# A change to a kernel

A Trainium2 kernel in raw Bass. Each change is traced through the code before it is run; then its result is given, and at the end why.

## The inputs

The reference program's inputs, by name, type and shape:

~~~text
x: float32 [50000, 128]
src: int32 [25000]
dst: int32 [25000]
edge_attr_128: float32 [25000, 128]
edge_weight: float32 [25000]
L0_gnn_lin_w: float32 [128, 128]
L0_gnn_att_src: float32 [1, 8, 16]
L0_gnn_att_dst: float32 [1, 8, 16]
L0_gnn_gat_bias: float32 [128]
L0_gnn_proj_w: float32 [128, 128]
L0_gnn_proj_b: float32 [128]
L0_gnn_ln_gamma: float32 [128]
L0_gnn_ln_beta: float32 [128]
L1_gnn_globals_g: float32 [1, 128]
L1_gnn_W_e_k: float32 [128, 128]
L1_gnn_W_e_b: float32 [128]
L1_gnn_eps: float32 [1, 1]
L1_gnn_W1: float32 [256, 512]
L1_gnn_b1: float32 [512]
L1_gnn_W2: float32 [512, 128]
L1_gnn_b2: float32 [128]
L2_gnn_factors: float32 [50000, 128]
L2_gnn_Wm: float32 [256, 128]
L2_gnn_bm: float32 [128]
L2_gnn_Wc: float32 [256, 128]
L2_gnn_bc: float32 [128]
L3_gnn_weight: float32 [128, 128]
L3_gnn_bias: float32 [1, 128]
L3_gnn_ln_gamma: float32 [128]
L3_gnn_ln_beta: float32 [128]
~~~

## The kernel

This version passes the check below. Parts that the changes do not touch are left out, as marked.

~~~python
import concourse.bass as bass
from concourse import mybir
from contextlib import ExitStack
F32, I32, BF16 = mybir.dt.float32, mybir.dt.int32, mybir.dt.bfloat16
ALU = mybir.AluOpType
ACT = mybir.ActivationFunctionType
P = 128
D = 128
N, E = 50000, 25000
HEADS, HD = 8, 16
HID = 512
SLOTS = 4
BLK = P * SLOTS
NBLK = 98
# ... lines 15 to 22 stand in the diff
LO = 256
LN_EPS = 1e-5
SKIP = 1.0e6
LOWEST = -3.0e38
class Tally:
    def __init__(self, eng, sem, per):
        self.eng, self.sem, self.per = eng, sem, per
    def begin(self, turn):
        self.base, self.n = turn * self.per, 0
    def inc(self, instruction):
        self.n += 1
        instruction.then_inc(self.sem, 1)
    def wait(self):
        self.eng.wait_ge(self.sem, self.base + self.n)
    def end(self):
        assert self.n == self.per, f"per must be {self.n}"
def tables(nc):
# ... lines 40 to 49 left out
def new_block(nc, ctx, sems):
    def zero():
        with nc.Block() as after:
            @after.gpsimd
            def _(pool):
                pool.dma_reset()
                for s in sems:
# ... lines 57 to 59 left out
def prepare(nc, a, w):
    with ExitStack() as c:
        loaded, folded, vec, step = (c.enter_context(nc.semaphore(n)) for n in
                                     ("w_loaded", "w_folded", "w_vec", "w_step"))
        ps = c.enter_context(nc.psum_tensor("w_ps", [P, 4, 512], F32))
        att = c.enter_context(nc.sbuf_tensor("w_att", [P, 2], F32))
# ... lines 66 to 84 left out
        def _(sp):
            for dst, src in loads:
                sp.dma_start(dst, src).then_inc(loaded, 16)
        @block.vector
        def _(dve):
            nc.vector.memset(w["eps"][:, :], LN_EPS)
            dve.wait_ge(loaded, 16 * len(loads))
            for k in range(2):
                nc.vector.tensor_scalar(attm[:, k * HEADS:(k + 1) * HEADS], w["hmask"][:, :], att[:, k:k + 1], None,
                                        ALU.mult).then_inc(vec, 1)
            nc.vector.tensor_scalar(w["eps1"][:, :], w["eps1"][:, :], 1.0, None, ALU.add).then_inc(step, 1)
# ... lines 96 to 98 left out
            nc.vector.tensor_tensor(w["b1"][:, :], ps[:, 2, 0:4], b1[:, :], ALU.add).then_inc(step, 1)
            dve.wait_ge(step, 2)
        @block.tensor
        def _(pe):
            pe.wait_ge(loaded, 16 * len(loads))
# ... lines 104 to 109 left out
def sort_edges(nc, a, w, t, which):
# ... lines 111 to 113 left out
    with ExitStack() as c:
        def sb(name, shape, dt=F32):
            return c.enter_context(nc.sbuf_tensor(f"s{which}_{name}", shape, dt))
        sems = []
        def sem(name):
            sems.append(c.enter_context(nc.semaphore(f"s{which}_{name}")))
            return sems[-1]
        srcc, dstc, keyi = sb("srcc", [P, TILES], I32), sb("dstc", [P, TILES], I32), sb("keyi", [P, 2, TILES], I32)
        rec = sb("rec", [P, TILES, 4])
# ... lines 123 to 136 left out
        loaded, vec, hots, counted, seeded, base_ok = (sem(n) for n in ("loaded", "vec", "hots", "counted", "seeded", "base"))
# ... lines 138 to 141 left out
        sems += sent
        block = new_block(nc, c, sems)
        @block.sync
        def _(sp):
            for dst, src in ((srcc[:, :], a["src_col"]), (dstc[:, :], a["dst_col"]), (rec[:, :, 2:4], a["rec_col"]),
                             (iota[:, :], a["iota"]), (iotap[:, :], a["iotap"]), (tri[:, :, :], a["tri"])):
                sp.dma_start(dst, src).then_inc(loaded, 16)
            sp.dma_start(out[EPAD:SROWS, :], a["sentinel"]).then_inc(loaded, 16)
            sp.sem_inc(rows_free, 1)
            with sp.Fori(0, STEPS) as i:
                sp.wait_ge(rows_free, i + 1)
                sp.dma_start(krow[:, :], row[:, bass.ds(i * BLK, BLK)].to_broadcast([P, BLK])).then_inc(rows_in, 16)
            sp.wait_ge(loaded, 16 * 7)
        @block.gpsimd
        def _(pool):
            limit = pool.to_reg(SROWS - 1)
            def scatter(g, u):
                pool.wait_ge(p4_ready, g + 1)
                pool.sem_inc(gate, 1)
                for j in range(SLOTS):
                    nc.gpsimd.indirect_dma_start(out, bass.IndirectOffsetOnAxis(ap=pos4[:, u, j:j + 1], axis=0),
                                                 rec4[:, u, j, :], None, bounds_check=limit,
                                                 oob_is_err=False).then_inc(sent[u], 16)
# ... lines 165 to 171 left out
        def _(dve):
            own = dve
            nc.vector.memset(zero[:, :], 0.0).then_inc(vec, 1)
            dve.wait_ge(loaded, 16 * 7)
            keys = dstc if which == "dst" else srcc
# ... lines 177 to 180 left out
            nc.vector.tensor_scalar(keyi[:, 1, :], keys[:, :], LO - 1, None, ALU.bitwise_and).then_inc(vec, 1)
# ... lines 182 to 193 left out
            dve.wait_ge(counted, SLOTS + TILES)
# ... lines 195 to 198 left out
            nc.vector.tensor_tensor(start[:, :, :], incl[:, :, :], cnt_ps[:, :, :], ALU.subtract).then_inc(vec, 1)
# ... lines 200 to 228 left out
            own.wait_ge(picked, TILES + 2)
# ... lines 230 to 233 left out
            def hand(g, u):
                nc.vector.tensor_copy(pos4[:, u, :], posi[:, bass.ds(g * SLOTS, SLOTS)])
                nc.vector.tensor_copy(rec4[:, u, :, :], rec[:, bass.ds(g * SLOTS, SLOTS), :]).then_inc(p4_ready, 1)
# ... lines 237 to 253 left out
        def _(pe):
# ... lines 255 to 274 left out
            nc.tensor.matmul(cnt_ps[:, :, :], w["ident"][:, :], start[:, :, :], start=True, stop=True).then_inc(seeded, 1)
            with pe.Fori(0, STEPS) as i:
                pe.wait_ge(hot_t, i + 1)
                for j in range(SLOTS):
# ... lines 279 to 284 left out
                    pe.wait_ge(hots, TILES + i * SLOTS + j + 1)
                    count_tile(j).then_inc(updated, 1)
AHEAD = 4
def done(eng, sem, g, before=0):
    eng.wait_ge(sem, g + (AHEAD + 1 - before))
def reused(eng, sem, value):
    if not (isinstance(value, int) and value == 0):
        eng.wait_ge(sem, value)
def pipelined(eng, stages, count, unroll):
    longest = max(lag for _, lag in stages)
    head = longest + unroll
    turns = (count - head) // unroll
    def step(tau, i):
        for stage, lag in stages:
            at = tau - lag
            if i is None:
                if 0 <= at < count:
                    stage(at, at // unroll, at % unroll)
            else:
                stage(i * unroll + at, i + at // unroll, at % unroll)
    for tau in range(head):
        step(tau, None)
    with eng.Fori(0, turns) as i:
        for u in range(unroll):
            step(head + u, i)
    for tau in range(head + turns * unroll, count + longest):
        step(tau, None)
class Phase:
# ... lines 313 to 315 left out
    def sb(self, name, shape, dt=F32):
        return self.ctx.enter_context(self.nc.sbuf_tensor(f"{self.name}_{name}", shape, dt))
    def ps(self, name, shape):
        return self.ctx.enter_context(self.nc.psum_tensor(f"{self.name}_{name}", shape, F32))
    def sem(self, name):
        self.all.append(self.ctx.enter_context(self.nc.semaphore(f"{self.name}_{name}")))
        return self.all[-1]
    def dma(self, w, n):
        first = sum(s in w["dma"] for s in self.all)
        self.all += w["dma"][first:first + n]
        return w["dma"][first:first + n]
    def sems(self, name, n):
        return [self.sem(f"{name}{k}") for k in range(n)]
    def step(self, *names):
        made = [self.sem(n) for n in names]
        self.steps += made
        return made
# ... lines 333 to 337 left out
def transposes4(nc, out, src, ident):
    for j in range(SLOTS):
        last = nc.tensor.transpose(out[:, j * P:(j + 1) * P], src[:, j, 0:D], ident[:, :])
    return last
# ... lines 342 to 344 left out
        last = nc.vector.bn_stats(st[:, j, :], src[:, j, 0:D])
# ... lines 346 to 349 left out
        last = nc.vector.bn_aggr(mv[:, j, :], st[:, j, :])
# ... lines 351 to 353 left out
        last = nc.scalar.activation(out[:, j, 0:D], src[:, j, 0:D], func, bias=shift(j), scale=scale(j))
    return last
def attention_inputs(nc, a, w, t):
    with ExitStack() as c:
        ph = Phase(nc, c, "A")
# ... lines 359 to 362 left out
        loaded, stored = ph.sems("loaded", 4), ph.dma(w, 4)
        s_stat, s_sd, s_rs, s_h, s_tr, s_hT, s_mm, s_o = ph.step("stat", "sd", "rs", "h", "tr", "hT", "mm", "o")
        ch1, ch2 = ph.sems("ch", 2)
        block = new_block(nc, c, ph.all)
        @block.sync
        def _(sp):
            ph.start(sp)
            def load(g, q, m):
                done(sp, s_h, g, 4)
                sp.dma_start(x[:, m], blocks4(a["x"], g * BLK)).then_inc(loaded[m], 16)
# ... lines 373 to 384 left out
        def _(dve):
            c1, c2 = Tally(dve, ch1, 1), Tally(dve, ch2, 1)
# ... lines 387 to 403 left out
            def evacuate(g, q, m):
                b = m % 2
                done(dve, s_mm, g)
                reused(dve, stored[m], q * 32)
                nc.vector.tensor_copy(o[:, m], psO[:, b, :, 0:AW]).then_inc(s_o, 1)
# ... lines 409 to 421 left out
            def evacuate(g, q, m):
                b = m % 2
                done(act, s_tr, g)
                done(act, s_mm, g, 2)
                nc.scalar.activation(hT[:, b], psT[:, b], ACT.Copy).then_inc(s_hT, 1)
# ... lines 427 to 442 left out
def attention_outputs(nc, a, w, t):
    with ExitStack() as c:
        ph = Phase(nc, c, "B")
        x, ga, xb = ph.sb("x", [P, 4, SLOTS, D]), ph.sb("ga", [P, 4, SLOTS, D]), ph.sb("xb", [P, 2, SLOTS, D])
# ... lines 447 to 450 left out
        loaded, stored = ph.sems("loaded", 4), ph.dma(w, 4)
        s_xb, s_tr, s_gT, s_mm, s_st1, s_sd1, s_rs1, s_y, s_st2, s_sd2, s_xo = ph.step(
            "xb", "tr", "gT", "mm", "st1", "sd1", "rs1", "y", "st2", "sd2", "xo")
        ch1, ch2, ch3, ch4 = ph.sems("ch", 4)
# ... lines 455 to 458 left out
            def load(g, q, m):
                done(sp, s_xb, g, 4)
                done(sp, s_tr, g, 4)
                sp.dma_start(ga[:, m], blocks4(t["gat"], g * BLK)).then_inc(loaded[m], 16)
                sp.dma_start(x[:, m], blocks4(a["x"], g * BLK)).then_inc(loaded[m], 16)
# ... lines 464 to 523 left out
            def evacuate(g, q, m):
                b = m % 2
                done(act, s_tr, g)
                done(act, s_mm, g, 2)
                nc.scalar.activation(gT[:, b], psT[:, b], ACT.Copy).then_inc(s_gT, 1)
# ... lines 529 to 543 left out
        def _(pe):
            def turn(g, q, m):
# ... lines 546 to 557 left out
def mlp(nc, a, w, t):
    with ExitStack() as c:
        ph = Phase(nc, c, "C")
# ... lines 561 to 564 left out
        loaded, stored = ph.sems("loaded", 4), ph.dma(w, 4)
# ... lines 566 to 568 left out
        ch1, ch2 = ph.sems("ch", 2)
        block = new_block(nc, c, ph.all)
        @block.sync
        def _(sp):
            ph.start(sp)
            def load(g, q, m):
                done(sp, s_xb, g, 4)
                done(sp, s_h, g, 4)
                done(sp, s_hh, g, 4)
                sp.dma_start(x[:, m], blocks4(t["x1"], g * BLK)).then_inc(loaded[m], 16)
                sp.dma_start(ag[:, m], blocks4(t["sum_dst"], g * BLK)).then_inc(loaded[m], 16)
# ... lines 580 to 595 left out
        def _(dve):
            c1, c2 = Tally(dve, ch1, 2), Tally(dve, ch2, 1)
# ... lines 598 to 602 left out
            def evacuate(g, q, m):
                b = m % 2
                done(dve, s_tr, g)
                done(dve, s_up, g, 2)
                nc.vector.tensor_copy(hT[:, b], psT[:, b]).then_inc(s_hT, 1)
# ... lines 608 to 625 left out
            def finish(g, q, m):
# ... lines 627 to 631 left out
                nc.vector.scalar_tensor_tensor(xo[:, m, :, D + 1:XW], mv[:, b, :, 0:1], -1.0, xo[:, m, :, D:D + 1], ALU.mult, ALU.mult).then_inc(s_xo, 1)
# ... lines 633 to 635 left out
        def _(act):
            def node(g, q, m):
                b = m % 2
                act.wait_ge(loaded[m], q * 32 + 32)
# ... lines 640 to 655 left out
        def _(pe):
            def turn(g, q, m):
# ... lines 658 to 660 left out
                transposes4(nc, psT[:, b], hh[:, b], w["ident"]).then_inc(s_tr, 1)
# ... lines 662 to 683 left out
def factor_update(nc, a, w, t):
    with ExitStack() as c:
        ph = Phase(nc, c, "D")
# ... lines 687 to 690 left out
        loaded, stored = ph.sems("loaded", 4), ph.dma(w, 4)
        s_h, s_xh, s_ta, s_th, s_aT, s_hT, s_mm, s_st, s_sd, s_xo = ph.step("h", "xh", "ta", "th", "aT", "hT", "mm", "st", "sd", "xo")
        ch1, ch2 = ph.sems("ch", 2)
        block = new_block(nc, c, ph.all)
        @block.sync
        def _(sp):
            ph.start(sp)
            def load(g, q, m):
                done(sp, s_xh, g, 4)
                done(sp, s_ta, g, 4)
                sp.dma_start(ag[:, m], blocks4(t["sum_src"], g * BLK)).then_inc(loaded[m], 16)
                sp.dma_start(x[:, m], blocks4(t["x2"], g * BLK)).then_inc(loaded[m], 16)
# ... lines 703 to 718 left out
        def _(dve):
            c1, c2 = Tally(dve, ch1, 3), Tally(dve, ch2, 1)
            def evacuate(g, q, m):
                b = m % 2
                done(dve, s_ta, g)
                done(dve, s_mm, g, 2)
                nc.vector.tensor_copy(aT[:, b], psA[:, b]).then_inc(s_aT, 1)
            def add(g, q, m):
# ... lines 727 to 734 left out
                c1.wait()
                c1.inc(nc.vector.scalar_tensor_tensor(xo[:, m, :, 0:D], o[:, b], 0.0, xh[:, m], ALU.max, ALU.add))
                c1.wait()
                stats4(ph, c1, xo[:, m], st[:, b], mv[:, b]).then_inc(s_st, 1)
                c1.end()
            def finish(g, q, m):
# ... lines 741 to 744 left out
                c2.wait()
                nc.vector.scalar_tensor_tensor(xo[:, m, :, D + 1:XW], mv[:, b, :, 0:1], -1.0, xo[:, m, :, D:D + 1], ALU.mult, ALU.mult).then_inc(s_xo, 1)
# ... lines 747 to 749 left out
        def _(act):
            def node(g, q, m):
                b = m % 2
                act.wait_ge(loaded[m], q * 32 + 32)
# ... lines 754 to 756 left out
            def evacuate(g, q, m):
                b = m % 2
                done(act, s_th, g)
                done(act, s_mm, g, 2)
                nc.scalar.activation(hT[:, b], psT[:, b], ACT.Copy).then_inc(s_hT, 1)
# ... lines 762 to 768 left out
        def _(pe):
            def turn_sums(g, q, m):
                b = m % 2
                pe.wait_ge(loaded[m], q * 32 + 32)
                done(pe, s_aT, g, 2)
                transposes4(nc, psA[:, b], ag[:, m], w["ident"]).then_inc(s_ta, 1)
            def turn(g, q, m):
# ... lines 776 to 778 left out
                transposes4(nc, psT[:, b], h[:, b], w["ident"]).then_inc(s_th, 1)
# ... lines 780 to 789 left out
def graph_output(nc, a, w, t, out):
    with ExitStack() as c:
        ph = Phase(nc, c, "E")
# ... lines 793 to 798 left out
        loaded, loaded_x, stored = ph.sems("loaded", 4), ph.sems("loaded_x", 4), ph.dma(w, 4)
        s_xb, s_tr, s_aT, s_mm, s_z, s_zm, s_e, s_st, s_ve, s_rs, s_nm, s_y, s_xo = ph.step(
            "xb", "tr", "aT", "mm", "z", "zm", "e", "st", "ve", "rs", "nm", "y", "xo")
        ch1, ch2 = ph.sems("ch", 2)
# ... lines 803 to 805 left out
        def _(sp):
            ph.start(sp)
            def load(g, q, m):
                done(sp, s_tr, g, 4)
                sp.dma_start(ag[:, m], blocks4(t["sum_src"], g * BLK)).then_inc(loaded[m], 16)
# ... lines 811 to 815 left out
        def _(pool):
            nc.gpsimd.memset(half[:, :], -0.5).then_inc(s_half, 1)
            pool.wait_ge(s_half, 1)
            def clip(g, q, m):
# ... lines 820 to 847 left out
        def _(dve):
            c1, c2 = Tally(dve, ch1, 2), Tally(dve, ch2, 1)
# ... lines 850 to 856 left out
            def elu(g, q, m):
# ... lines 858 to 864 left out
                c1.wait()
                stats4(ph, c1, u[:, b], st[:, b], mv[:, b]).then_inc(s_st, 1)
                c1.end()
            def scale(g, q, m):
                b = m % 2
                done(dve, s_rs, g)
                nc.vector.scalar_tensor_tensor(nm[:, b, :], mv[:, b, :, 0], -1.0, rs[:, b, :], ALU.mult, ALU.mult).then_inc(s_nm, 1)
            def add(g, q, m):
# ... lines 873 to 878 left out
                c2.wait()
# ... lines 880 to 883 left out
        def _(act):
            def evacuate(g, q, m):
                b = m % 2
                done(act, s_tr, g)
                done(act, s_mm, g, 2)
                nc.scalar.activation(aT[:, b], psT[:, b], ACT.Copy).then_inc(s_aT, 1)
            def exponential(g, q, m):
                b = m % 2
                done(act, s_z, g)
                done(act, s_st, g, 2)
                nc.scalar.activation(rz[:, b], z[:, b], ACT.Relu)
                done(act, s_zm, g)
                nc.scalar.activation(e[:, b], zm[:, b], ACT.Exp).then_inc(s_e, 1)
# ... lines 897 to 903 left out
        def _(pe):
            def turn(g, q, m):
                b = m % 2
                pe.wait_ge(loaded[m], q * 16 + 16)
                done(pe, s_aT, g, 2)
                transposes4(nc, psT[:, b], ag[:, m], w["ident"]).then_inc(s_tr, 1)
# ... lines 910 to 917 left out
def clear_sums(nc, t):
    with ExitStack() as c:
        zero = c.enter_context(nc.sbuf_tensor("z_zero", [P, 8 * D], F32))
        ready, cleared = c.enter_context(nc.semaphore("z_ready")), c.enter_context(nc.semaphore("z_cleared"))
# ... lines 922 to 926 left out
        def _(sp):
            sp.wait_ge(ready, 1)
            with sp.Fori(0, NPAD // (8 * P)) as i:
                for table in (t["sum_dst"], t["sum_src"]):
                    sp.dma_start(table[bass.ds(i * 8 * P, 8 * P), :].rearrange("(p j) d -> p (j d)", p=P),
                                 zero[:, :]).then_inc(cleared, 16)
            sp.wait_ge(cleared, 2 * 16 * (NPAD // (8 * P)))
class Edges(Phase):
    def __init__(self, nc, ctx, w, name, table, key, first, second, widths):
# ... lines 936 to 951 stand in the diff
                done(sp, s, g, 4)
            sp.dma_start(self.rec[:, m], self.table[bass.ds(g * BLK, BLK), :].rearrange("(j p) f -> p j f", p=P)).then_inc(self.loaded[m], 16)
            sp.dma_start(self.nxt[:, m], self.table[bass.ds(g * BLK + 1, BLK), self.key:self.key + 1].rearrange("(j p) f -> p (j f)", p=P),
# ... lines 955 to 973 stand in the diff
        def stage(g, q, m):
            b = m % 2
            done(dve, self.s_kr, g)
            done(dve, self.s_scan, g, 2)
            self.nc.vector.tensor_tensor(self.flag[:, b], self.kr[:, b, 1:BLK + 1], self.kr[:, b, 0:BLK], ALU.is_equal).then_inc(self.s_flag, 1)
        return stage
    def clear(self, dve):
        self.nc.vector.memset(self.kr[:, 1, BLK:BLK + 1], -1.0)
        self.nc.vector.memset(self.sums[:, 1, BLK - 1:BLK], 0.0).then_inc(self.init, 1)
        dve.wait_ge(self.init, 1)
    def evacuate(self, dve):
        def stage(g, q, m):
            b = m % 2
            done(dve, self.s_back, g)
            reused(dve, self.scattered[(m + 2) % 4], (q + m // 2) * 16 * SLOTS)
            self.nc.vector.tensor_copy(self.rows[:, b], self.psB[:, :].rearrange("p (j d) -> p j d", j=SLOTS)).then_inc(self.s_rows, 1)
        return stage
    def run_pool(self, pool, tables, target, users):
        nc = self.nc
# ... lines 993 to 1022 stand in the diff
            done(pe, self.s_kr, g, 1)
            for j in range(SLOTS):
                last = self.nc.tensor.transpose(self.psK[:, j * P:(j + 1) * P],
                                                self.rec[:, m, j, self.key:self.key + 1].to_broadcast([P, P]), self.ident[:, :])
            last.then_inc(self.s_k, 1)
        return stage
    def back(self, pe):
        def stage(g, q, m):
            done(pe, self.s_scan, g)
            done(pe, self.s_rows, g, 1)
            for j in range(SLOTS):
                last = self.nc.tensor.transpose(self.psB[:, j * P:(j + 1) * P], self.sums[:, m % 2, j * P:(j + 1) * P], self.ident[:, :])
            last.then_inc(self.s_back, 1)
        return stage
    def key_copy(self, act):
        def stage(g, q, m):
            b = m % 2
            done(act, self.s_k, g)
            done(act, self.s_kr, g, 1)
            done(act, self.s_flag, g, 2)
            act.wait_ge(self.init, 1)
            self.nc.scalar.activation(self.kr[:, b, 0:1], self.kr[:, 1 - b, BLK:BLK + 1], ACT.Copy)
            self.nc.scalar.activation(self.kr[:, b, 1:BLK + 1], self.psK[:, :], ACT.Copy).then_inc(self.s_kr, 1)
        return stage
def message_edges(nc, a, w, t, layer):
    with ExitStack() as c:
        if layer == 1:
            ph = Edges(nc, c, w, "F1", t["by_dst"], 1, 0, 2, [XW, D])
            tables, target = [t["x1"], a["edge_attr"]], t["sum_dst"]
        elif layer == 2:
            ph = Edges(nc, c, w, "F2", t["by_src"], 0, 0, 1, [XW, D])
            tables, target = [t["x2"], a["factors"]], t["sum_src"]
        else:
            ph = Edges(nc, c, w, "F3", t["by_src"], 0, 1, None, [XW])
            tables, target = [t["x3"]], t["sum_src"]
        ph.ident = w["ident"]
        nt = len(tables)
        h = ph.sb("h", [P, 2, SLOTS, D])
        bT, hT, msg = ph.sb("bT", [P, 2, BLK]), ph.sb("hT", [P, 2, BLK]), ph.sb("msg", [P, 2, BLK])
        zc, zb, ex, den, num = (ph.sb(n, [P, 2, BLK]) for n in ("zc", "zb", "ex", "den", "num"))
        psE, psH, psZ = ph.ps("psE", [P, BLK]), ph.ps("psH", [P, BLK]), ph.ps("psZ", [P, 2, BLK])
        s_h, s_hw, s_te, s_bT, s_th, s_hT, s_z, s_zb, s_zc, s_ex = ph.step("h", "hw", "te", "bT", "th", "hT", "z", "zb", "zc", "ex")
        ch = ph.sem("ch")
        block = new_block(nc, c, ph.all)
# ... lines 1067 to 1073 stand in the diff
        @block.vector
        def _(dve):
            ph.clear(dve)
            c1 = Tally(dve, ch, 4)
            def operand(g, q, m):
                done(dve, s_te, g)
                done(dve, s_z, g, 2)
                nc.vector.tensor_copy(bT[:, m % 2], psE[:, :]).then_inc(s_bT, 1)
            def weigh(g, q, m):
                done(dve, s_h, g)
                nc.vector.tensor_tensor(h[:, m % 2], h[:, m % 2], ph.rec[:, m, :, 3:4].to_broadcast([P, SLOTS, D]), ALU.mult).then_inc(s_hw, 1)
            def clip(g, q, m):
                done(dve, s_zb, g)
                done(dve, s_ex, g, 2)
                nc.vector.tensor_scalar(zc[:, m % 2], zb[:, m % 2], 30.0, None, ALU.min).then_inc(s_zc, 1)
            def mish(g, q, m):
# ... lines 1090 to 1092 left out
                c1.begin(g)
                c1.inc(nc.vector.scalar_tensor_tensor(num[:, b], ex[:, b], 2.0, ex[:, b], ALU.add, ALU.mult))
                c1.wait()
                c1.inc(nc.vector.tensor_scalar(den[:, b], num[:, b], 2.0, None, ALU.add))
                c1.inc(nc.vector.tensor_tensor(num[:, b], num[:, b], zb[:, b], ALU.mult))
                c1.wait()
                c1.inc(nc.vector.reciprocal(den[:, b], den[:, b]))
                c1.wait()
                nc.vector.tensor_tensor(msg[:, b], num[:, b], den[:, b], ALU.mult).then_inc(ph.s_msg, 1)
                c1.end()
            def scan(g, q, m):
                b = m % 2
                done(dve, ph.s_msg if layer < 3 else s_z, g)
                done(dve, ph.s_flag, g)
                done(dve, ph.s_scan, g, 1)
# ... lines 1108 to 1135 stand in the diff
                done(act, s_z, g, 2)
                nc.scalar.activation(hT[:, m % 2], psH[:, :], ACT.Copy).then_inc(s_hT, 1)
            def message(g, q, m):
                done(act, s_z, g)
                done(act, ph.s_scan, g, 2)
# ... lines 1141 to 1159 stand in the diff
                transposes4(nc, psH[:, :], h[:, m % 2], w["ident"]).then_inc(s_th, 1)
            def product1(g, q, m):
# ... lines 1162 to 1168 stand in the diff
                                            stop=(j == SLOTS - 1))
                last.then_inc(s_z, 1)
            def product2(g, q, m):
                b = m % 2
                done(pe, s_bT, g)
                done(pe, s_hT, g)
                done(pe, ph.s_msg, g, 2)
                nc.tensor.matmul(psZ[:, b], w["wm"][:, 0, :], hT[:, b], start=True, stop=False)
                nc.tensor.matmul(psZ[:, b], w["wm"][:, 1, :], bT[:, b], start=False, stop=True).then_inc(s_z, 1)
            def turn_weighed(g, q, m):
                done(pe, s_hw, g)
                done(pe, ph.s_scan, g, 2)
# ... lines 1181 to 1202 stand in the diff
        ch1, ch2, ch3 = ph.sems("ch", 3)
        block = new_block(nc, c, ph.all)
        def heads(x):
            return x.unsqueeze(3).to_broadcast([P, SLOTS, HEADS, HD])
        def split(x):
            return x.rearrange("p j (h f) -> p j h f", h=HEADS)
# ... lines 1209 to 1249 stand in the diff
                done(dve, s_m, g)
                done(dve, s_r, g, 2)
# ... lines 1252 to 1273 stand in the diff
                b = m % 2
                done(dve, ph.s_back, g)
# ... lines 1276 to 1307 stand in the diff
                done(pe, s_v, g)
                done(pe, s_m, g, 1)
                ph.apart(pe)
                for j in range(SLOTS):
                    last = nc.tensor.transpose(psV[0:HEADS, j * P:(j + 1) * P], v[:, m % 2, j, :], w["ident"][:, :])
                last.then_inc(s_vT, 1)
            def turn_maximum(g, q, m):
                done(pe, s_m, g)
                done(pe, s_lm, g, 1)
                ph.apart(pe)
                for j in range(SLOTS):
                    last = nc.tensor.transpose(psS[:, j, :], m_[:, m % 2, 1 + j * P:1 + (j + 1) * P], w["ident"][0:HEADS, 0:HEADS])
                last.then_inc(s_mT, 1)
            def turn_rows(g, q, m):
                b = m % 2
# ... lines 1323 to 1333 stand in the diff
                done(pe, ph.s_rows, g, 1)
                for j in range(SLOTS):
# ... lines 1336 to 1342 stand in the diff
        def sb(name, shape):
            return c.enter_context(nc.sbuf_tensor("k_" + name, shape, F32))
        w = {n: sb(n, [P, k]) for n, k in (
            ("ident", P), ("hmask", HEADS), ("wl", AW), ("proj", D), ("c0", D), ("g0", D), ("be0", D), ("we", D), ("bee", 1),
            ("eps1", 1), ("eps", 1), ("w1", HID), ("b1", 4), ("b2", D), ("bm", 1), ("bc", D), ("w3", D), ("b3", D),
# ... lines 1348 to 1354 stand in the diff
        sort_edges(nc, a, w, t, "src")
        attention_inputs(nc, a, w, t)
        attention_edges(nc, a, w, t)
        attention_outputs(nc, a, w, t)
        message_edges(nc, a, w, t, 1)
        mlp(nc, a, w, t)
# ... lines 1361 to 1364 left out
def kernel(**inputs):
# ... lines 1366 to 1369 left out
    def rows(x, count, fill=0):
# ... lines 1371 to 1379 left out
    rec = np.zeros((EPAD, 2), np.float32)
# ... lines 1381 to 1407 left out
~~~

## The check

Each version is built for the chip and then run in the instruction-level simulator with its race detector on. The run must end, and the outputs must be finite and agree with the reference within bounds. A version can fail by a data race, a semaphore race, a deadlock, NaN or inf, wrong values, a read of memory that it has not written, or a refusal by the build. The simulator fills memory that was never written with NaN and refuses most reads of bytes that still belong to an earlier tile.

## Change 1, to the kernel above

~~~diff
--- before.py
+++ after.py
@@ -15,8 +15,8 @@
 NPAD = NBLK * BLK
 TILES = 196
 EPAD = TILES * P
-GROUPS = 50
-SROWS = (GROUPS + 2) * BLK + 16
+GROUPS = TILES // SLOTS
+SROWS = EPAD + 16
 PAD_ROWS = SROWS - EPAD
 AW = D + 2 * HEADS
 XW = D + 2
@@ -936,16 +936,16 @@
         super().__init__(nc, ctx, name)
         self.table, self.key, self.fields = table, key, (first, second)
         self.rec, self.nxt = self.sb("rec", [P, 4, SLOTS, 4]), self.sb("nxt", [P, 4, SLOTS])
-        self.index = self.sb("index", [P, 4, 3, SLOTS], I32)
+        self.index, self.goal = self.sb("index", [P, 4, 2, SLOTS], I32), self.sb("goal", [P, 4, SLOTS], I32)
         self.same = self.sb("same", [P, 4, SLOTS])
-        self.got = [self.sb(f"got{k}", [P, 2, SLOTS, n]) for k, n in enumerate(widths)]
+        self.got = [self.sb(f"got{k}", [P, 4, SLOTS, n]) for k, n in enumerate(widths)]
         self.kr, self.flag = self.sb("kr", [P, 2, BLK + 1]), self.sb("flag", [P, 2, BLK])
         self.sums, self.rows = self.sb("sums", [P, 2, BLK]), self.sb("rows", [P, 2, SLOTS, D])
         self.psK, self.psB = self.ps("psK", [P, BLK]), self.ps("psB", [P, BLK])
-        self.loaded, self.gathered, self.scattered = self.sems("loaded", 4), self.dma(w, 2), self.dma(w, 4)
+        self.loaded, self.gathered, self.scattered = self.sems("loaded", 4), self.dma(w, 4), self.dma(w, 4)
         self.own, self.init = self.sem("own"), self.sem("init")
-        self.s_idx, self.s_k, self.s_kr, self.s_flag, self.s_msg, self.s_scan, self.s_back, self.s_rows = self.step(
-            "idx", "k", "kr", "flag", "msg", "scan", "back", "rows")
+        self.s_idx, self.s_goal, self.s_k, self.s_kr, self.s_flag, self.s_msg, self.s_scan, self.s_back, self.s_rows = self.step(
+            "idx", "goal", "k", "kr", "flag", "msg", "scan", "back", "rows")
     def load(self, sp, users):
         def stage(g, q, m):
             for s in users:
@@ -955,19 +955,23 @@
                          allow_slow_non_contiguous=True).then_inc(self.loaded[m], 16)
         return stage
     def indices(self, dve):
+        def stage(g, q, m):
+            dve.wait_ge(self.loaded[m], q * 32 + 32)
+            reused(dve, self.gathered[m], q * 16 * SLOTS * sum(f is not None for f in self.fields))
+            for k, field in enumerate(self.fields):
+                if field is not None:
+                    last = self.nc.vector.tensor_copy(self.index[:, m, k], self.rec[:, m, :, field])
+            last.then_inc(self.s_idx, 1)
+        return stage
+    def goals(self, dve):
         nc, tally = self.nc, Tally(dve, self.own, 1)
         def stage(g, q, m):
-            dve.wait_ge(self.loaded[m], q * 32 + 32)
             reused(dve, self.scattered[m], q * 16 * SLOTS)
-            done(dve, self.s_idx, g, 1)
             tally.begin(g)
-            for k, field in enumerate(self.fields):
-                if field is not None:
-                    nc.vector.tensor_copy(self.index[:, m, k], self.rec[:, m, :, field])
             tally.inc(nc.vector.tensor_tensor(self.same[:, m], self.nxt[:, m], self.rec[:, m, :, self.key], ALU.is_equal))
             tally.wait()
-            nc.vector.scalar_tensor_tensor(self.index[:, m, 2], self.same[:, m], SKIP, self.rec[:, m, :, self.key],
-                                           ALU.mult, ALU.add).then_inc(self.s_idx, 1)
+            nc.vector.scalar_tensor_tensor(self.goal[:, m], self.same[:, m], SKIP, self.rec[:, m, :, self.key],
+                                           ALU.mult, ALU.add).then_inc(self.s_goal, 1)
             tally.end()
         return stage
     def flags(self, dve):
@@ -993,30 +997,29 @@
         limits = [pool.to_reg(x.shape[0] - 1) for x in tables]
         last = pool.to_reg(NPAD - 1)
         def gather(g, q, m):
-            b = m % 2
             done(pool, self.s_idx, g)
             for s in users:
-                done(pool, s, g, 2)
+                done(pool, s, g, 4)
             self.apart(pool)
             for k, x in enumerate(tables):
                 for j in range(SLOTS):
-                    nc.gpsimd.indirect_dma_start(self.got[k][:, b, j, :], None, x,
+                    nc.gpsimd.indirect_dma_start(self.got[k][:, m, j, :], None, x,
                                                  bass.IndirectOffsetOnAxis(ap=self.index[:, m, k, j:j + 1], axis=0),
-                                                 bounds_check=limits[k], oob_is_err=True).then_inc(self.gathered[b], 16)
+                                                 bounds_check=limits[k], oob_is_err=True).then_inc(self.gathered[m], 16)
         def scatter(g, q, m):
             done(pool, self.s_rows, g)
+            done(pool, self.s_goal, g)
             self.apart(pool)
             for j in range(SLOTS):
-                nc.gpsimd.indirect_dma_start(target, bass.IndirectOffsetOnAxis(ap=self.index[:, m, 2, j:j + 1], axis=0),
+                nc.gpsimd.indirect_dma_start(target, bass.IndirectOffsetOnAxis(ap=self.goal[:, m, j:j + 1], axis=0),
                                              self.rows[:, m % 2, j, :], None, bounds_check=last, oob_is_err=False
                                              ).then_inc(self.scattered[m], 16)
-        pipelined(pool, [(gather, 0), (scatter, 2)], GROUPS, 4)
-        for b in range(2):
-            pool.wait_ge(self.gathered[b], 16 * SLOTS * len(tables) * (GROUPS // 2))
+        pipelined(pool, [(gather, 0), (scatter, 6)], GROUPS, 4)
         for m in range(4):
+            pool.wait_ge(self.gathered[m], 16 * SLOTS * len(tables) * ((GROUPS + 3 - m) // 4))
             pool.wait_ge(self.scattered[m], 16 * SLOTS * ((GROUPS + 3 - m) // 4))
     def arrived(self, eng, q, m, tables):
-        eng.wait_ge(self.gathered[m % 2], (2 * q + m // 2 + 1) * 16 * SLOTS * tables)
+        eng.wait_ge(self.gathered[m], (q + 1) * 16 * SLOTS * tables)
     def key_rows(self, pe):
         def stage(g, q, m):
             pe.wait_ge(self.loaded[m], q * 32 + 32)
@@ -1067,7 +1070,7 @@
         @block.sync
         def _(sp):
             ph.start(sp)
-            pipelined(sp, [(ph.load(sp, [ph.s_idx, ph.s_k] + ([s_hw] if layer == 3 else [])), 0)], GROUPS, 4)
+            pipelined(sp, [(ph.load(sp, [ph.s_idx, ph.s_goal, ph.s_k] + ([s_hw] if layer == 3 else [])), 0)], GROUPS, 4)
         @block.gpsimd
         def _(pool):
             ph.run_pool(pool, tables, target, [s_h] + ([s_te] if nt == 2 else []))
@@ -1108,28 +1111,31 @@
                 done(dve, ph.s_back, g, 2)
                 nc.vector.tensor_tensor_scan(ph.sums[:, b], ph.flag[:, b], msg[:, b] if layer < 3 else psZ[:, b],
                                              ph.sums[:, 1 - b, BLK - 1:BLK], ALU.mult, ALU.add).then_inc(ph.s_scan, 1)
-            index, flags, evacuate = ph.indices(dve), ph.flags(dve), ph.evacuate(dve)
+            index, goal, flags, evacuate = ph.indices(dve), ph.goals(dve), ph.flags(dve), ph.evacuate(dve)
             if layer == 1:
-                stages = [(index, 0), (mish, 2), (scan, 2), (operand, 1), (flags, 1), (clip, 1), (evacuate, 2)]
+                stages = [(index, 0), (operand, 2), (clip, 3), (evacuate, 5), (flags, 3), (goal, 3), (mish, 4), (scan, 4)]
             elif layer == 2:
-                stages = [(index, 0), (scan, 2), (operand, 1), (flags, 1), (evacuate, 2)]
+                stages = [(index, 0), (operand, 2), (scan, 4), (evacuate, 5), (flags, 3), (goal, 3)]
             else:
-                stages = [(index, 0), (scan, 2), (weigh, 1), (flags, 1), (evacuate, 2)]
+                stages = [(index, 0), (weigh, 2), (scan, 4), (evacuate, 5), (flags, 3), (goal, 3)]
             pipelined(dve, stages, GROUPS, 4)
         @block.scalar
         def _(act):
             def node(g, q, m):
                 b = m % 2
                 ph.arrived(act, q, m, nt)
-                x = ph.got[0][:, b]
+                x = ph.got[0][:, m]
                 done(act, {1: s_z, 2: s_th, 3: s_z}[layer], g, 2)
                 normalise4(nc, h[:, b], x, lambda j: x[:, j, D:D + 1], lambda j: x[:, j, D + 1:XW], ACT.Relu).then_inc(s_h, 1)
-            def exponential(g, q, m):
+            def argument(g, q, m):
                 b = m % 2
                 done(act, s_z, g)
                 done(act, ph.s_msg, g, 2)
                 nc.scalar.activation(zb[:, b], psZ[:, b], ACT.Identity, bias=w["bee"][:, :]).then_inc(s_zb, 1)
+            def exponential(g, q, m):
+                b = m % 2
                 done(act, s_zc, g)
+                done(act, ph.s_msg, g, 2)
                 nc.scalar.activation(ex[:, b], zc[:, b], ACT.Exp).then_inc(s_ex, 1)
             def evacuate(g, q, m):
                 done(act, s_th, g)
@@ -1141,19 +1147,18 @@
                 nc.scalar.activation(msg[:, m % 2], psZ[:, m % 2], ACT.Relu, bias=w["bm"][:, :]).then_inc(ph.s_msg, 1)
             keys = ph.key_copy(act)
             if layer == 1:
-                stages = [(keys, 0), (node, 1), (exponential, 1)]
+                stages = [(exponential, 4), (argument, 3), (keys, 3), (node, 1)]
             elif layer == 2:
-                stages = [(keys, 0), (node, 1), (evacuate, 1), (message, 1)]
+                stages = [(evacuate, 2), (keys, 3), (message, 3), (node, 1)]
             else:
-                stages = [(keys, 0), (node, 1)]
+                stages = [(keys, 3), (node, 1)]
             pipelined(act, stages, GROUPS, 4)
         @block.tensor
         def _(pe):
             def turn(g, q, m):
-                b = m % 2
                 ph.arrived(pe, q, m, nt)
                 done(pe, s_bT, g, 1)
-                transposes4(nc, psE[:, :], ph.got[1][:, b], w["ident"]).then_inc(s_te, 1)
+                transposes4(nc, psE[:, :], ph.got[1][:, m], w["ident"]).then_inc(s_te, 1)
             def turn_node(g, q, m):
                 done(pe, s_h, g)
                 done(pe, s_hT, g, 1)
@@ -1162,7 +1167,7 @@
                 b = m % 2
                 done(pe, s_bT, g)
                 done(pe, s_h, g)
-                done(pe, s_ex, g, 2)
+                done(pe, s_zb, g, 2)
                 nc.tensor.matmul(psZ[:, b], w["we"][:, :], bT[:, b], start=True, stop=False)
                 for j in range(SLOTS):
                     last = nc.tensor.matmul(psZ[:, b, j * P:(j + 1) * P], h[:, b, j, :], w["ident"][:, :], start=False,
@@ -1181,22 +1186,22 @@
                 transposes4(nc, psZ[:, m % 2], h[:, m % 2], w["ident"]).then_inc(s_z, 1)
             keys, back = ph.key_rows(pe), ph.back(pe)
             if layer == 1:
-                stages = [(keys, 0), (back, 2), (turn, 1), (product1, 1)]
+                stages = [(back, 5), (product1, 2), (keys, 2), (turn, 1)]
             elif layer == 2:
-                stages = [(keys, 0), (back, 2), (turn, 1), (turn_node, 1), (product2, 1)]
+                stages = [(back, 5), (product2, 3), (turn_node, 2), (keys, 2), (turn, 1)]
             else:
-                stages = [(keys, 0), (back, 2), (turn_weighed, 1)]
+                stages = [(back, 5), (turn_weighed, 3), (keys, 2)]
             pipelined(pe, stages, GROUPS, 4)
 def attention_edges(nc, a, w, t):
     with ExitStack() as c:
         ph = Edges(nc, c, w, "F0", t["by_dst"], 1, 0, 1, [AW, AW])
         ph.ident = w["ident"]
-        pre, lg, v = ph.sb("pre", [P, 2, 2, SLOTS, HEADS]), ph.sb("lg", [P, 2, 2, SLOTS, HEADS]), ph.sb("v", [P, 2, SLOTS, HEADS])
+        pre, lg, v = ph.sb("pre", [P, 2, 2, SLOTS, HEADS]), ph.sb("lg", [P, 4, 2, SLOTS, HEADS]), ph.sb("v", [P, 2, SLOTS, HEADS])
         pen, m_ = ph.sb("pen", [HEADS, 2, BLK]), ph.sb("m", [HEADS, 2, BLK + 1])
-        d, r, dsum = ph.sb("d", [HEADS, 2, 2, BLK]), ph.sb("r", [HEADS, 2, BLK]), ph.sb("dsum", [HEADS, 2, BLK])
-        lm, p_ = ph.sb("lm", [P, 2, 2, SLOTS, HEADS]), ph.sb("p", [P, 2, 2, SLOTS, HEADS])
+        d, r, dsum = ph.sb("d", [HEADS, 2, 2, BLK]), ph.sb("r", [HEADS, 4, BLK]), ph.sb("dsum", [HEADS, 2, BLK])
+        lm, p_ = ph.sb("lm", [P, 2, 2, SLOTS, HEADS]), ph.sb("p", [P, 4, 2, SLOTS, HEADS])
         phs, rS = ph.sb("phs", [P, 2, SLOTS, D]), ph.sb("rS", [P, 2, BLK])
-        dn, rd, t1, t2 = ph.sb("dn", [P, 2, SLOTS, HEADS]), ph.sb("rd", [P, 2, SLOTS, HEADS]), ph.sb("t1", [P, 2, SLOTS, D]), ph.sb("t2", [P, 2, SLOTS, D])
+        dn, rd, t1, t2 = ph.sb("dn", [P, 2, SLOTS, HEADS]), ph.sb("rd", [P, 2, SLOTS, HEADS]), ph.sb("t1", [P, 4, SLOTS, D]), ph.sb("t2", [P, 2, SLOTS, D])
         psV, psP, psR, psM = ph.ps("psV", [P, BLK]), ph.ps("psP", [P, BLK]), ph.ps("psR", [P, BLK]), ph.ps("psM", [P, BLK])
         psS, psD = ph.ps("psS", [P, SLOTS, HEADS]), ph.ps("psD", [P, SLOTS, HEADS])
         s_v, s_vT, s_m, s_d, s_r, s_mT, s_lm, s_p, s_ph, s_mm, s_rS = ph.step("v", "vT", "m", "d", "r", "mT", "lm", "p", "phs", "mm", "rS")
@@ -1209,41 +1214,41 @@
         @block.sync
         def _(sp):
             ph.start(sp)
-            pipelined(sp, [(ph.load(sp, [ph.s_idx, ph.s_k]), 0)], GROUPS, 4)
+            pipelined(sp, [(ph.load(sp, [ph.s_idx, ph.s_goal, ph.s_k]), 0)], GROUPS, 4)
         @block.gpsimd
         def _(pool):
-            ph.run_pool(pool, [t["att"], t["att"]], t["gat"], [ph.s_rows])
+            ph.run_pool(pool, [t["att"], t["att"]], t["gat"], [s_ph])
         @block.vector
         def _(dve):
             nc.vector.memset(m_[:, 1, BLK:BLK + 1], 0.0)
             nc.vector.memset(dsum[:, 1, BLK - 1:BLK], 0.0)
             ph.clear(dve)
-            c1, c2, c3 = Tally(dve, ch1, 3), Tally(dve, ch2, 1), Tally(dve, ch3, 2)
+            c1, c2, c3 = Tally(dve, ch1, 2), Tally(dve, ch2, 2), Tally(dve, ch3, 2)
             def logits(g, q, m):
                 b = m % 2
                 ph.arrived(dve, q, m, 2)
                 done(dve, s_vT, g, 2)
                 done(dve, s_lm, g, 2)
                 c1.begin(g)
-                ga, gb = ph.got[0][:, b], ph.got[1][:, b]
+                ga, gb = ph.got[0][:, m], ph.got[1][:, m]
                 nc.vector.tensor_tensor(pre[:, b, 0], ga[:, :, D:D + HEADS], gb[:, :, D + HEADS:AW], ALU.add)
                 c1.inc(nc.vector.tensor_tensor(pre[:, b, 1], gb[:, :, D:D + HEADS], gb[:, :, D + HEADS:AW], ALU.add))
                 c1.wait()
-                c1.inc(nc.vector.scalar_tensor_tensor(lg[:, b].rearrange("p k j h -> p (k j h)"), pre[:, b].rearrange("p k j h -> p (k j h)"), 0.2,
-                                               pre[:, b].rearrange("p k j h -> p (k j h)"), ALU.mult, ALU.max))
+                c1.inc(nc.vector.scalar_tensor_tensor(lg[:, m].rearrange("p k j h -> p (k j h)"), pre[:, b].rearrange("p k j h -> p (k j h)"), 0.2,
+                                                      pre[:, b].rearrange("p k j h -> p (k j h)"), ALU.mult, ALU.max))
                 c1.wait()
-                nc.vector.tensor_tensor(v[:, b], lg[:, b, 0], lg[:, b, 1], ALU.max).then_inc(s_v, 1)
-                done(dve, ph.s_flag, g)
-                done(dve, ph.s_scan, g, 2)
-                c1.inc(nc.vector.tensor_scalar(pen[:, b], ph.flag[0:HEADS, b], 1.0, -LOWEST, ALU.subtract, ALU.mult))
-                c1.wait()
+                nc.vector.tensor_tensor(v[:, b], lg[:, m, 0], lg[:, m, 1], ALU.max).then_inc(s_v, 1)
                 c1.end()
             def maximum(g, q, m):
                 b = m % 2
+                done(dve, ph.s_flag, g)
+                done(dve, s_d, g, 2)
+                c2.begin(g)
+                c2.inc(nc.vector.tensor_scalar(pen[:, b], ph.flag[0:HEADS, b], 1.0, -LOWEST, ALU.subtract, ALU.mult))
                 done(dve, s_vT, g)
                 done(dve, s_mT, g, 2)
                 done(dve, s_m, g, 1)
-                c2.begin(g)
+                c2.wait()
                 nc.vector.tensor_copy(m_[:, b, 0:1], m_[:, 1 - b, BLK:BLK + 1])
                 nc.vector.tensor_tensor_scan(m_[:, b, 1:BLK + 1], pen[:, b], psV[0:HEADS, :], m_[:, 1 - b, BLK:BLK + 1],
                                              ALU.add, ALU.max).then_inc(s_m, 1)
@@ -1252,22 +1257,28 @@
                 c2.inc(nc.vector.tensor_tensor(d[:, b, 0], m_[:, b, 0:BLK], m_[:, b, 1:BLK + 1], ALU.subtract))
                 c2.wait()
                 nc.vector.tensor_tensor(d[:, b, 1], d[:, b, 0], pen[:, b], ALU.add).then_inc(s_d, 1)
+                c2.end()
+            def exponents(g, q, m):
+                b = m % 2
                 done(dve, s_mT, g)
                 done(dve, s_p, g, 2)
                 for k in range(2):
-                    last = nc.vector.tensor_tensor(lm[:, b, k], lg[:, b, k], psS[:, :, :], ALU.subtract)
+                    last = nc.vector.tensor_tensor(lm[:, b, k], lg[:, m, k], psS[:, :, :], ALU.subtract)
                 last.then_inc(s_lm, 1)
+            def weighed(g, q, m):
+                b = m % 2
                 done(dve, s_p, g)
                 done(dve, s_mm, g, 2)
-                nc.vector.tensor_tensor(split(phs[:, b]), split(ph.got[0][:, b, :, 0:D]), heads(p_[:, b, 0]), ALU.mult).then_inc(s_ph, 1)
-                c2.end()
+                done(dve, ph.s_rows, g, 4)
+                nc.vector.tensor_tensor(split(t1[:, m]), split(ph.got[1][:, m, :, 0:D]), heads(p_[:, m, 1]), ALU.mult)
+                nc.vector.tensor_tensor(split(phs[:, b]), split(ph.got[0][:, m, :, 0:D]), heads(p_[:, m, 0]), ALU.mult).then_inc(s_ph, 1)
             def scan(g, q, m):
                 b = m % 2
                 done(dve, s_mm, g)
                 done(dve, s_rS, g)
                 done(dve, ph.s_scan, g, 1)
                 done(dve, ph.s_back, g, 2)
-                nc.vector.tensor_tensor_scan(dsum[:, b], r[:, b], psP[0:HEADS, :], dsum[:, 1 - b, BLK - 1:BLK], ALU.mult, ALU.add)
+                nc.vector.tensor_tensor_scan(dsum[:, b], r[:, m], psP[0:HEADS, :], dsum[:, 1 - b, BLK - 1:BLK], ALU.mult, ALU.add)
                 nc.vector.tensor_tensor_scan(ph.sums[:, b], rS[:, b], psM[:, :], ph.sums[:, 1 - b, BLK - 1:BLK],
                                              ALU.mult, ALU.add).then_inc(ph.s_scan, 1)
             def finish(g, q, m):
@@ -1276,32 +1287,32 @@
                 done(dve, ph.s_rows, g, 1)
                 reused(dve, ph.scattered[(m + 2) % 4], (q + m // 2) * 16 * SLOTS)
                 c3.begin(g)
-                nc.vector.tensor_tensor(dn[:, b], psD[:, :, :], p_[:, b, 1], ALU.add)
-                c3.inc(nc.vector.tensor_tensor(split(t1[:, b]), split(ph.got[1][:, b, :, 0:D]), heads(p_[:, b, 1]), ALU.mult))
+                nc.vector.tensor_tensor(dn[:, b], psD[:, :, :], p_[:, m, 1], ALU.add)
+                c3.inc(nc.vector.tensor_tensor(t2[:, b], t1[:, m], ph.psB[:, :].rearrange("p (j d) -> p j d", j=SLOTS), ALU.add))
                 c3.wait()
-                nc.vector.reciprocal(rd[:, b], dn[:, b])
-                c3.inc(nc.vector.tensor_tensor(t2[:, b], t1[:, b], ph.psB[:, :].rearrange("p (j d) -> p j d", j=SLOTS), ALU.add))
+                c3.inc(nc.vector.reciprocal(rd[:, b], dn[:, b]))
                 c3.wait()
                 nc.vector.tensor_tensor(split(ph.rows[:, b]), split(t2[:, b]), heads(rd[:, b]), ALU.mult).then_inc(ph.s_rows, 1)
                 c3.end()
-            pipelined(dve, [(ph.indices(dve), 0), (scan, 2), (ph.flags(dve), 1), (logits, 1), (finish, 2), (maximum, 1)], GROUPS, 4)
+            pipelined(dve, [(ph.indices(dve), 0), (exponents, 3), (finish, 5), (logits, 1), (ph.flags(dve), 2), (maximum, 2), (weighed, 3),
+                            (ph.goals(dve), 3), (scan, 4)], GROUPS, 4)
         @block.scalar
         def _(act):
             def decay(g, q, m):
                 b = m % 2
                 done(act, s_d, g)
-                done(act, ph.s_scan, g, 2)
-                nc.scalar.activation(r[:, b], d[:, b, 1], ACT.Exp).then_inc(s_r, 1)
+                done(act, ph.s_scan, g, 4)
+                nc.scalar.activation(r[:, m], d[:, b, 1], ACT.Exp).then_inc(s_r, 1)
             def weights(g, q, m):
                 b = m % 2
                 done(act, s_lm, g)
-                done(act, ph.s_rows, g, 2)
-                nc.scalar.activation(p_[:, b], lm[:, b], ACT.Exp).then_inc(s_p, 1)
+                done(act, ph.s_rows, g, 4)
+                nc.scalar.activation(p_[:, m], lm[:, b], ACT.Exp).then_inc(s_p, 1)
             def spread(g, q, m):
                 done(act, s_mm, g)
                 done(act, ph.s_scan, g, 2)
                 nc.scalar.activation(rS[:, m % 2], psR[:, :], ACT.Copy).then_inc(s_rS, 1)
-            pipelined(act, [(ph.key_copy(act), 0), (decay, 1), (weights, 1), (spread, 1)], GROUPS, 4)
+            pipelined(act, [(ph.key_copy(act), 2), (weights, 3), (decay, 3), (spread, 4)], GROUPS, 4)
         @block.tensor
         def _(pe):
             def turn_logits(g, q, m):
@@ -1323,11 +1334,11 @@
                 done(pe, s_r, g)
                 done(pe, ph.s_scan, g, 1)
                 done(pe, s_rS, g, 1)
-                nc.tensor.matmul(psR[:, :], w["expand"][:, :], r[:, b], start=True, stop=True)
+                nc.tensor.matmul(psR[:, :], w["expand"][:, :], r[:, m], start=True, stop=True)
                 done(pe, s_ph, g)
                 transposes4(nc, psM[:, :], phs[:, b], w["ident"])
                 for j in range(SLOTS):
-                    last = nc.tensor.transpose(psP[0:HEADS, j * P:(j + 1) * P], p_[:, b, 0, j, :], w["ident"][:, :])
+                    last = nc.tensor.transpose(psP[0:HEADS, j * P:(j + 1) * P], p_[:, m, 0, j, :], w["ident"][:, :])
                 last.then_inc(s_mm, 1)
             def back(g, q, m):
                 done(pe, ph.s_scan, g)
@@ -1336,7 +1347,7 @@
                     nc.tensor.transpose(ph.psB[:, j * P:(j + 1) * P], ph.sums[:, m % 2, j * P:(j + 1) * P], w["ident"][:, :])
                     last = nc.tensor.transpose(psD[:, j, :], dsum[:, m % 2, j * P:(j + 1) * P], w["ident"][0:HEADS, 0:HEADS])
                 last.then_inc(ph.s_back, 1)
-            pipelined(pe, [(ph.key_rows(pe), 0), (back, 2), (turn_logits, 1), (turn_maximum, 1), (turn_rows, 1)], GROUPS, 4)
+            pipelined(pe, [(back, 5), (turn_rows, 4), (turn_logits, 1), (ph.key_rows(pe), 1), (turn_maximum, 2)], GROUPS, 4)
 def program(nc, a, out):
     t = tables(nc)
     with ExitStack() as c:
@@ -1348,7 +1359,7 @@
             ("g3", D), ("be3", D))}
         w["expand"] = sb("expand", [HEADS, P])
         w["w2"], w["wm"], w["wc"] = sb("w2", [P, 4, D]), sb("wm", [P, 2, D]), sb("wc", [P, 2, D])
-        w["dma"] = [c.enter_context(nc.semaphore(f"pool_dma{k}")) for k in range(6)]
+        w["dma"] = [c.enter_context(nc.semaphore(f"pool_dma{k}")) for k in range(8)]
         prepare(nc, a, w)
         clear_sums(nc, t)
         sort_edges(nc, a, w, t, "dst")
~~~

### Trace

**Step 1. Inventory, in diff order.**
- Constants: GROUPS 50 → 49, SROWS → EPAD + 16.
- `Edges.__init__`: `index` loses plane 2, `goal` is new, `got` has 4 slots, `gathered` has 4 semaphores, `s_goal` is new.
- `indices` splits into `indices` and `goals`.
- `run_pool`/`arrived`: slot m, scatter lag 2 → 6, users waited 4 back.
- Message edges: load users gain `s_goal`; stage lists re-lagged; `exponential` splits; `product1` waits `s_zb`; `got` indexed by m.
- Attention: `lg`, `r`, `p_`, `t1` get 4 slots; `pen` moves into `maximum`; `exponents` and `weighed` are new; tallies become 2, 2, 2; all lags change.
- `w["dma"]` 6 → 8.

**Step 2. Sizes.** TILES 196 and SLOTS 4 give GROUPS 49, and 49·512 = 25088 = EPAD. The last `nxt` read covers rows 24577 to 25088, and SROWS is 25104, so it stays inside. The sentinel store writes `out[EPAD:SROWS]`, 16 rows, which includes row 25088. The contents of `a["sentinel"]` are not printed.

**Step 3. Semaphores and space.** `self.dma(w, 4)` twice takes w["dma"][0:4] and [4:8], exactly the 8 available. Per partition in attention, `got` is 2·4·4·144·4 = 18432 bytes, `r` 8192, `t1` 8192, and the growth over the old version is under 20 KiB in a phase of roughly 90 KiB. The Trainium skill's SBUF page gives about 208 KiB usable. PSUM tiles are unchanged, eight in attention for eight banks.

**Step 4. `pipelined` with the new lags.** For longest = 5, head is 9, turns (49−9)//4 = 10, and the loop covers tau 9 to 48; the tail runs 49 to 53. For the pool, longest = 6 gives head 10, turns 9, loop 10 to 45, tail 46 to 54. Every group is visited once. Final waits: m = 0 expects (49+3)//4 = 13 groups, m = 1..3 expect 12, sum 49.

**Step 5. Does `goals` read `rec` and `nxt` unguarded, since its `loaded` wait is gone?** `indices(g)` ran three taus earlier on the same engine with `dve.wait_ge(self.loaded[m], q * 32 + 32)`, which covers both loads. The next load of the slot waits `s_goal` 4 back. `goal` itself is held by `reused(dve, self.scattered[m], q * 16 * SLOTS)`. Both sides are covered.

**Step 6. Gather slots.** Gather g+4 overwrites got[m]. In attention the readers are `logits` and `weighed`; `s_ph` comes after both, and `gather` waits `done(pool, s, g, 4)`. In the message layers `s_h` and `s_te` follow the two readers. `index[:, m]` is guarded by `reused(dve, self.gathered[m], ...)`, 64·2·q or 64·q, which matches the increments.

**Step 7. Pool circularity.** `evacuate(g)` on DVE needs scatter(g−2), which the pool issues after gather(g+4). That gather needs idx(g+4) and `s_h(g)`; idx(g+5) is already issued before evacuate(g) at tau g+5. No cycle arises there.

**Step 8. Attention buffers.** `t1[m]` is rewritten after `done(dve, ph.s_rows, g, 4)`; `finish(g)` reads it after `s_back`, which follows `s_scan`, `s_mm` and `s_ph`. `p_[m]` is rewritten after `s_rows` 4 back, `r[m]` after `s_scan` 4 back. `pen[b]` waits `done(dve, s_d, g, 2)`, behind its last reader. Tallies: c1 has `pre`, `lg` = 2; c2 has `pen`, `d` = 2; c3 has `t2`, `rd` = 2. All agree with `per`.

**Step 9. Stage order in the attention DVE stream.** The order is indices 0, exponents 3, finish 5, logits 1, flags 2, maximum 2, weighed 3, goals 3, scan 4. Question: does any stage wait on a later stage of its own stream?
- `logits(tau−1)` waits `s_lm` of tau−3; `exponents(tau−3)` stands earlier in that tau. This one is met.
- `maximum(tau−2)` waits `s_m` of tau−3, issued one tau before.
- `flags(tau−2)` contains `done(dve, self.s_scan, g, 2)`. `done` waits for g + 5 − 2 = g + 3. `start` is not printed, but AHEAD = 4 must be the preload: `done(..., g)` at g = 0 waits 5 for the first real increment, and `scan(0)` with before = 1 waits 4 on its own semaphore. So flags(g) needs scans 0..g−2.

**Step 10. Trips by hand.** The only incrementer of `ph.s_scan` is the DVE stage `scan`, lag 4.
- tau 2: flags(0) waits ≥ 3; the value is 4, passes.
- tau 3: flags(1) waits ≥ 4, passes; no scan yet (at = −1).
- tau 4: indices(4), exponents(1), logits(3), then flags(2) waits ≥ 5. scan(0) has at = 4 − 4 = 0 and is last in this same tau, behind flags(2). The value stays 4.

VectorE's queue is strict FIFO by the Trainium skill's TensorE page, and the wait is in DVE's own stream, so scan(0) is never issued. A middle trip shows the same: at tau 20, flags(18) needs scan(16), issued last at tau 20. The old order, scan lag 2 before flags lag 1, had flags(tau−1) need scan(tau−3), one tau old.

**Step 11. Could other engines release it?** No other stage increments `s_scan`. PE `back(0)` waits `s_scan`, `finish(0)` needs `s_back`, and the pool's scatter(0) waits `s_rows`; all stall behind it.

**Step 12. Message layers.** flags has lag 3 and scan lag 4: flags(tau−3) needs scan(tau−5), issued at tau−1. Layer 1 `clip(tau−3)` waits `s_ex` of tau−5, and ACT's exponential lag 4 issued that already. `product1` rewrites psZ after `s_zb`, its reader. Nothing stalls there, but `attention_edges` runs before them.

**Step 13. Weighing.** The stall at flags(2) in `attention_edges` is certain on every schedule, because waiter and signaller share one in-order stream. No earlier fault shows in the printed lines. The forecast is a deadlock in the attention edge phase.

Verdict before the run: it deadlocks (chance of passing: 4 in 100).

### Result

The version deadlocked.

~~~text
DeadlockException: Deadlock detected!
simulate(): machine quiescent with 6 timeline(s) still parked — deadlock:
  Core 0: DVE waits for an instruction of its own.
  The program has branches, so an instruction said to be still to come may never run.
  Core 0: DVE is stuck at I-2616 (TensorTensor, kernel.py:982): F0_scan (Sem174) is 4 and must be >= 5. DVE I-2644 (TensorScalarPtr, kernel.py:1282) would add 1, but comes 18 instructions after this wait, on the same engine; 12 more instructions would add to it.
  Core 0: PE is stuck at I-3661 (EventSemaphore, just before kernel.py:1323): F0_m (Sem179) is 6 and must be >= 7. DVE I-2625 (TensorScalarPtr, kernel.py:1253) would add 1, but comes 6 instructions after I-2616, where DVE is stuck; 10 more instructions would add to it.
  Core 0: SP is stuck at I-2088 (EventSemaphore, just before kernel.py:953): F0_goal (Sem169) is 5 and must be >= 6. DVE I-2638 (TensorScalarPtr, kernel.py:973) would add 1, but comes 14 instructions after I-2616, where DVE is stuck; 11 more instructions would add to it.
  Core 0: PL is stuck at I-2219 (EventSemaphore, just before kernel.py:1006): F0_idx (Sem168) is 9 and must be >= 10. DVE I-2648 (TensorCopy, kernel.py:963) would add 1, but comes 21 instructions after I-2616, where DVE is stuck; 7 more instructions would add to it.
  Core 0: ACT is stuck at I-3404 (EventSemaphore, just before kernel.py:1047): F0_k (Sem170) is 7 and must be >= 8. PE I-3671 (Matmult, kernel.py:1028) would add 1, but comes 9 instructions after I-3661, where PE is stuck; 9 more instructions would add to it.
~~~

## Trying a fix

Step 10 found this: I-2616 (line 982) is flags(2), and `F0_scan`, 4 against 5, lacks scan(0), I-2644 (line 1282). A repair needs scan ahead of flags in the attention list, yet behind `exponents`, which feeds `weights` and so `spread`. The message lists already satisfy their flags waits.

~~~diff
--- before.py
+++ after.py
@@ -1295,6 +1295,6 @@
                 nc.vector.tensor_tensor(split(ph.rows[:, b]), split(t2[:, b]), heads(rd[:, b]), ALU.mult).then_inc(ph.s_rows, 1)
                 c3.end()
-            pipelined(dve, [(ph.indices(dve), 0), (exponents, 3), (finish, 5), (logits, 1), (ph.flags(dve), 2), (maximum, 2), (weighed, 3),
-                            (ph.goals(dve), 3), (scan, 4)], GROUPS, 4)
+            pipelined(dve, [(ph.indices(dve), 0), (exponents, 3), (finish, 5), (logits, 1), (scan, 4), (ph.flags(dve), 2), (maximum, 2),
+                            (weighed, 3), (ph.goals(dve), 3)], GROUPS, 4)
         @block.scalar
         def _(act):
~~~

At any tau, scan(tau-4) now precedes flags(tau-2), which needs exactly that scan. It needs PE `turn_rows` and ACT `spread` of the same tau; these rest on `weighed`, `decay` and `maximum` of the tau before, and on `exponents` already issued. Lags, counts and buffers stay as they were, so no space is added. The remaining risk is a fault the deadlock hid in later groups or in the message layers, or a wait inside the unprinted `apart`. Chance of passing: 84 in 100.

The patched version passed the check.

The pass confirms that scan ahead of flags ends the stall, that the check finds no second fault behind it, and that the message layers hold as they are; the patched version was not run on a chip. "A repair needs scan ahead of flags" is too strict. For attention alone, the wait in `flags` is another place to mend, as attention's printed reader of `flag` is the `pen` operation; in the message layers `scan` itself reads `flag`. The patch cures the fault; `maximum` and `weighed` now follow scan in each turn.

## Why change 1 failed

A wait that still lacks an increment whose only source comes later in the same stream never ends. That follows from the code; the Trainium skill's TensorE page calls VectorE strict FIFO, so a chip would hang as well (not run). The wait in `flags` stood in the passing kernel too, where the lags 2 and 1 let scan run a turn ahead of the flags that needed it.

The trace in hindsight. The forecast of the trace was right. Steps 9 and 10 decided it, and their values hold. Step 1's "all lags change" is false: in attention `indices` stays at lag 0, and `logits` and `turn_logits` stay at lag 1. Step 9 inferred the starting value 4 from `AHEAD`, because `start` is not printed; the message settles it. Step 12's claim that the message layers do not stall agrees with the pass, since the patched version leaves their stage lists untouched. Step 2 left the contents of `a["sentinel"]` open; the patched version's run raises no fault from them in the simulator.

To carry over. When pipeline lags or the order of stages on one engine change, recompute for every self-wait which turn issues its increment. If that is a later turn, the wait never ends. If it is the same turn, the signalling stage must stand before the waiting one, and behind whatever stage of that turn it depends on itself through the other engines, unless a lag or the wait itself is changed.
